# Per-hop normalisation moved into the table and layernorm blocks and split into halves, with one semaphore wait fewer per bucket in the placement scan

A Trainium2 kernel in raw Bass, reviewed for correctness before it was run.

## The reference

~~~python
import numpy as np
import jax
import jax.numpy as jnp
def _softmax(x, axis=-1):
    return jax.nn.softmax(x, axis=axis)
def _gelu(x):
    return jax.nn.gelu(x, approximate=True)
def _silu(x):
    return jax.nn.silu(x)
def _sigmoid(x):
    return jax.nn.sigmoid(x)
def _layernorm(x, axis=-1, eps=1e-05):
    m = jnp.mean(x, axis=axis, keepdims=True)
    v = jnp.var(x, axis=axis, keepdims=True)
    return (x - m) / jnp.sqrt(v + eps)
def _scatter_add(tgt, idx, src, axis=0):
    return tgt.at[idx].add(src)
def _segment_sum(src, seg, n):
    return jax.ops.segment_sum(src, seg, n)
kernel_name = 'mk_gnn_resnorm_d2_gnn_r8_558a12'
def setup_inputs(seed: int=0):
    np.random.seed(seed)
    _w = jnp.asarray
    def _rec_inputs():
        import jax
        import jax.numpy as jnp
        _gk = jax.random.key(seed)
        x = -2.02e-05 + 0.1 * jax.random.normal(jax.random.fold_in(_gk, 1), (6250, 64), jnp.float32)
        src = jax.random.randint(jax.random.fold_in(_gk, 2), (200000,), 0, 6250, jnp.int32)
        dst = jnp.minimum((6250 * jax.random.uniform(jax.random.fold_in(_gk, 3), (200000,)) ** 2.0).astype(jnp.int32), 49999)
        _o = jnp.argsort(dst, stable=True)
        src = src[_o]
        dst = dst[_o]
        edge_type_50 = jax.random.randint(jax.random.fold_in(_gk, 12), (200000,), 0, 50, jnp.int32)
        return (x, src, dst, edge_type_50)
    x, src, dst, edge_type_50 = _rec_inputs()
    def _L0_gnn_setup():
        import jax, jax.numpy as jnp
        import numpy as np
        N_HOPS = 2
        LEAKY_SLOPE = 0.2
        EPS = 1e-12
        key = jax.random.key(seed)
        k1, k2, k3, k4, k5, k6 = jax.random.split(key, 6)
        N, R, C, E = (12500, 50, 64, 125000)
        return {'entity_emb': jax.random.normal(k1, (N, C), dtype=jnp.float32) * 0.1, 'relation_emb': jax.random.normal(k2, (R, C), dtype=jnp.float32) * 0.1, 'fc_w': jax.random.normal(k3, (C, 2 * C), dtype=jnp.float32) * 0.1, 'fc_b': jax.random.normal(k4, (C,), dtype=jnp.float32) * 0.1, 'edge_index': jax.random.randint(k5, (2, E), 0, N, dtype=jnp.int64), 'edge_type': jax.random.randint(k6, (E,), 0, R, dtype=jnp.int64)}
    _L0_gnn_all = _L0_gnn_setup()
    _L0_gnn_in = {k: v for k, v in _L0_gnn_all.items() if k in ('relation_emb', 'fc_w', 'fc_b')}
    del _L0_gnn_all
    def _L1_gnn_setup():
        import jax, jax.numpy as jnp
        import numpy as np
        N_NODES = 12500
        N_EDGES = 200000
        IN_DIM = 64
        OUT_DIM = 64
        FLAT = IN_DIM * OUT_DIM
        def _gru_cell(inp, hid, w_ih, w_hh, b_ih, b_hh):
            gi = w_ih @ inp + b_ih
            gh = w_hh @ hid + b_hh
            i_r, i_z, i_n = jnp.split(gi, 3)
            h_r, h_z, h_n = jnp.split(gh, 3)
            r = jax.nn.sigmoid(i_r + h_r)
            z = jax.nn.sigmoid(i_z + h_z)
            n = jnp.tanh(i_n + r * h_n)
            return (1.0 - z) * n + z * hid
        key = jax.random.key(seed)
        ks = jax.random.split(key, 8)
        x = jax.random.normal(ks[0], (N_NODES, IN_DIM), dtype=jnp.float32)
        row = jax.random.randint(ks[1], (N_EDGES,), 0, N_NODES)
        offs = jax.random.randint(ks[2], (N_EDGES,), 1, N_NODES)
        col = (row + offs) % N_NODES
        edge_index = jnp.stack([row, col]).astype(jnp.int64)
        limit = float(np.sqrt(6.0 / (IN_DIM + OUT_DIM)))
        initial_weight = jax.random.uniform(ks[3], (IN_DIM, OUT_DIM), jnp.float32, -limit, limit)
        s = 1.0 / np.sqrt(FLAT)
        w_ih = jax.random.uniform(ks[4], (3 * FLAT, FLAT), jnp.float32, -s, s)
        w_hh = jax.random.uniform(ks[5], (3 * FLAT, FLAT), jnp.float32, -s, s)
        b_ih = jax.random.uniform(ks[6], (3 * FLAT,), jnp.float32, -s, s)
        b_hh = jax.random.uniform(ks[7], (3 * FLAT,), jnp.float32, -s, s)
        return {'x': x, 'edge_index': edge_index, 'initial_weight': initial_weight, 'w_ih': w_ih, 'w_hh': w_hh, 'b_ih': b_ih, 'b_hh': b_hh}
    _L1_gnn_all = _L1_gnn_setup()
    _L1_gnn_in = {k: v for k, v in _L1_gnn_all.items() if k in ('initial_weight', 'w_ih', 'w_hh', 'b_ih', 'b_hh')}
    del _L1_gnn_all
    return {'x': x, 'src': src, 'dst': dst, 'edge_type_50': edge_type_50, 'L0_gnn_relation_emb': _L0_gnn_in['relation_emb'], 'L0_gnn_fc_w': _L0_gnn_in['fc_w'], 'L0_gnn_fc_b': _L0_gnn_in['fc_b'], 'L1_gnn_initial_weight': _L1_gnn_in['initial_weight'], 'L1_gnn_w_ih': _L1_gnn_in['w_ih'], 'L1_gnn_w_hh': _L1_gnn_in['w_hh'], 'L1_gnn_b_ih': _L1_gnn_in['b_ih'], 'L1_gnn_b_hh': _L1_gnn_in['b_hh']}
def reference(x, src, dst, edge_type_50, L0_gnn_relation_emb, L0_gnn_fc_w, L0_gnn_fc_b, L1_gnn_initial_weight, L1_gnn_w_ih, L1_gnn_w_hh, L1_gnn_b_ih, L1_gnn_b_hh):
    import jax
    import jax.numpy as jnp
    def _L0_gnn_ref(entity_emb, relation_emb, fc_w, fc_b, edge_index, edge_type):
        import jax, jax.numpy as jnp
        import numpy as np
        N_HOPS = 2
        LEAKY_SLOPE = 0.2
        EPS = 1e-12
        N = entity_emb.shape[0]
        head, tail = (edge_index[0], edge_index[1])
        rel_e = relation_emb[edge_type]
        def agg(emb):
            a_input = jnp.concatenate([emb[head], emb[tail]], axis=-1)
            h = a_input @ fc_w.T + fc_b
            e = jnp.sum(h * rel_e, axis=-1)
            e = jnp.where(e > 0, e, LEAKY_SLOPE * e)
            m = jax.ops.segment_max(e, head, num_segments=N)
            ex = jnp.exp(e - m[head])
            denom = jax.ops.segment_sum(ex, head, num_segments=N)
            w = ex / denom[head]
            agg_emb = jax.ops.segment_sum(emb[tail] * w[:, None], head, num_segments=N)
            agg_emb = agg_emb + emb
            return agg_emb
        emb = entity_emb
        for _ in range(N_HOPS):
            emb = agg(emb)
            nrm = jnp.sqrt(jnp.sum(emb * emb, axis=-1, keepdims=True))
            emb = emb / jnp.maximum(nrm, EPS)
        return emb
    def _L1_gnn_ref(x, edge_index, initial_weight, w_ih, w_hh, b_ih, b_hh):
        import jax, jax.numpy as jnp
        import numpy as np
        N_NODES = 12500
        N_EDGES = 200000
        IN_DIM = 64
        OUT_DIM = 64
        FLAT = IN_DIM * OUT_DIM
        def _gru_cell(inp, hid, w_ih, w_hh, b_ih, b_hh):
            gi = w_ih @ inp + b_ih
            gh = w_hh @ hid + b_hh
            i_r, i_z, i_n = jnp.split(gi, 3)
            h_r, h_z, h_n = jnp.split(gh, 3)
            r = jax.nn.sigmoid(i_r + h_r)
            z = jax.nn.sigmoid(i_z + h_z)
            n = jnp.tanh(i_n + r * h_n)
            return (1.0 - z) * n + z * hid
        num_nodes = x.shape[0]
        in_dim, out_dim = initial_weight.shape
        h = initial_weight.reshape(-1)
        weight = _gru_cell(h, h, w_ih, w_hh, b_ih, b_hh).reshape(in_dim, out_dim)
        loop = jnp.arange(num_nodes, dtype=edge_index.dtype)
        row = jnp.concatenate([edge_index[0], loop])
        col = jnp.concatenate([edge_index[1], loop])
        deg = jax.ops.segment_sum(jnp.ones_like(col, dtype=x.dtype), col, num_segments=num_nodes)
        dis = jnp.where(deg > 0, jax.lax.rsqrt(jnp.maximum(deg, 1.0)), 0.0)
        norm = dis[row] * dis[col]
        xw = x @ weight
        msg = xw[row] * norm[:, None]
        out = jax.ops.segment_sum(msg, col, num_segments=num_nodes)
        return jax.nn.relu(out)
    edge_index = jnp.stack([src, dst])
    x = _layernorm(x + _L0_gnn_ref(x, L0_gnn_relation_emb, L0_gnn_fc_w, L0_gnn_fc_b, edge_index, edge_type_50), axis=-1)
    x = _layernorm(x + _L1_gnn_ref(x, edge_index, L1_gnn_initial_weight, L1_gnn_w_ih, L1_gnn_w_hh, L1_gnn_b_ih, L1_gnn_b_hh), axis=-1)
    return x
_drawn_inputs = setup_inputs
def setup_inputs(seed=0):
    import zlib
    import numpy as np
    out = dict(_drawn_inputs(seed))
    spreads = {}
    factors = {'L0_gnn_relation_emb': 3.461,
     'L0_gnn_fc_w': 4.466,
     'L0_gnn_fc_b': 5.629,
     'L1_gnn_w_hh': 2.704,
     'L1_gnn_b_ih': 8.0,
     'L1_gnn_b_hh': 8.0}
    for name, (base, spread) in spreads.items():
        noise = np.random.default_rng([zlib.crc32(name.encode()), seed]).standard_normal(out[name].shape)
        drawn = base * np.exp(spread * noise) if base else spread * noise
        out[name] = jnp.asarray(drawn.astype(out[name].dtype))
    for name, factor in factors.items():
        out[name] = (out[name] * factor).astype(out[name].dtype)
    return out
~~~

## The kernel before

This version passed the check below.

Parts that the change does not touch are left out, as marked.

~~~python
from contextlib import ExitStack
import concourse.bass as bass
from concourse import mybir
ALU = mybir.AluOpType
ACT = mybir.ActivationFunctionType
AX = mybir.AxisListType.X
F32 = mybir.dt.float32
BF16 = mybir.dt.bfloat16
I32 = mybir.dt.int32
P = 128
NODES = 125
BIG = float(2.0 ** 100)
NO_SCORE = -float(2.0 ** 97)
PAD_DST = 30000
PAD_LO = 200
KT = 4
GE = KT * P
def ds(start, n):
    return bass.ds(start, n)
def loop(eng, lo, hi, step=1):
    return eng.bass.Fori(lo, hi, step, engines=(eng.engine,), hint_back_edge=True)
def wait(eng, sem, value):
    if isinstance(value, int) and value <= 0:
        return
    eng.wait_ge(sem, value)
def wait_pool(pool, tick, sem, value):
    if isinstance(value, int) and value <= 0:
        return
    pool.wait_ge(sem, value)
    pool.sem_inc(tick, 1)
class Chain:
    def __init__(self, eng, sem, tick=None):
        self.eng, self.sem, self.tick, self.base, self.n = eng, sem, tick, 0, 0
    def __call__(self, ins):
        self.n += 1
        ins.then_inc(self.sem, 1)
        self.eng.wait_ge(self.sem, self.base + self.n)
    def mark(self, ins):
        self.n += 1
        ins.then_inc(self.sem, 1)
    def sync(self):
        self.eng.wait_ge(self.sem, self.base + self.n)
    def loop(self, hi, step, per, body):
        assert hi % step == 0
        before = self.base + self.n
# ... lines 46 to 51 left out
BLOCK_BACK = 4
# ... lines 53 to 57 left out
BLOCK_LEAD = 8
LAG = 3
UNROLL = 8
# ... lines 61 to 75 left out
PER_GROUP = 8
def gnn_kernel(nc, x, src, dst, typ, relT, fc_w, fc_b, w_ih, w_hh, h_col, h_mat, b_ih, b_hh, out):
    N, C = x.shape
    E = src.shape[0]
    R = relT.shape[1]
    NB = N // NODES
    assert NB * NODES == N and NODES <= P and NB % 10 == 0 and NB <= 64
    PS = 125
    ES = E // PS
    CUTS = [0, ES * 2 // 25, ES * 6 // 25, ES * 11 // 25, ES * 18 // 25, ES]
    HIDDEN = ES * 22 // 25
    assert PS * ES == E and all(c % 32 == 0 for c in CUTS + [HIDDEN])
    NG0 = -(-(E + NB * (GE - 1)) // GE)
    NG = -(-NG0 // 8) * 8
    T1 = NG * KT
    MIN_ROUNDS = -(-(-(-E // GE)) // UNROLL)
    NGD = -(-(-(-E // GE)) // 8) * 8
    GP = NGD // 4
    GLAST = E // GE
    TD = NGD * KT
    W = 128
    ONE, SC = C, C + 1
    FLAT = C * C
    KC = FLAT // P
    RC = 3 * FLAT // 512
    PC = KC // 4
    RING = 4
    K_HIST = 2 * (RC // 3)
    HISTS = (TD - 8) // (2 * RC - K_HIST) // 8 * 8
    AB = 2 * NB + 2
    with ExitStack() as ctx:
        def sb(name, shape, dt=F32):
            return ctx.enter_context(nc.sbuf_tensor(name, shape, dt))
        def sem(name):
            return ctx.enter_context(nc.semaphore(name))
        rec_d = nc.dram_tensor("rec_d", (P * T1, 4), I32).ap()
        tab_d = [nc.dram_tensor(f"tab{h}_d", (N, W), F32).ap() for h in range(2)]
        y_d = nc.dram_tensor("y_d", (N, C), F32).ap()
        gate_d = nc.dram_tensor("gate_d", (2 * RC, 512), F32).ap()
# ... lines 115 to 143 left out
        def scatter(pool, b, h):
            wait_pool(pool, tick, staged[h], b * 32 + 32)
            for j in range(16):
                pool.indirect_dma_start(
                    out=rec_d, out_offset=bass.IndirectOffsetOnAxis(ap=stage_row[:, h, j:j + 1], axis=0),
                    in_=stage_rec[:, h, j, :], in_offset=None).then_inc(scattered[h], 16)
        with ExitStack() as ph:
            def sb1(name, shape, dt=F32):
                return ph.enter_context(nc.sbuf_tensor(name, shape, dt))
            def ps1(name, shape, dt=F32):
                return ph.enter_context(nc.psum_tensor(name, shape, dt))
            def sem1(name):
                return ph.enter_context(nc.semaphore(name))
# ... lines 157 to 211 left out
            BY_DVE = NB // 10 // 2 * 10
# ... lines 213 to 255 left out
            def _(act):
# ... lines 257 to 262 left out
                act.wait_ge(idx_ld, 48)
                act.activation(rec[:, :, 1], idx_i[:, 1, :], ACT.Copy).then_inc(rec_rdy, 1)
                act.activation(rec[:, :, 2], idx_i[:, 2, :], ACT.Copy).then_inc(rec_rdy, 1)
                act.wait_ge(blk_rdy, 1)
                for b in range(BY_DVE, NB):
# ... lines 268 to 270 left out
                def evacuate(k, s):
                    act.wait_ge(piece_used, (k + 1) * PC)
                    act.activation(gate_row[:, s, :], ps_gate[:, s, :], ACT.Copy).then_inc(gate_cp, 1)
                    act.wait_ge(gate_cp, k + 1)
                    act.dma_start(gate_d[ds(k, 1), :], gate_row[:, s, :]).then_inc(gate_st[s], 16)
# ... lines 276 to 301 left out
            def _(pe):
# ... lines 303 to 338 left out
                for c in range(4):
                    pe.transpose(ps_t[:, 0, c * GP:(c + 1) * GP], lowest[:, c:c + 1].broadcast_to([GP, P]),
                                 ident_f[0:GP, 0:GP])
                pe.transpose(ps_t[:, 1, 0:GP], span[:].broadcast_to([GP, P]), ident_f[0:GP, 0:GP]).then_inc(lim_t, 1)
                for j in range(8):
                    count(j, j, first=(j == 0))
# ... lines 345 to 354 left out
            def _(dve):
# ... lines 356 to 403 left out
                def place(b0, n):
# ... lines 405 to 407 left out
                    def add():
                        link.mark(dve.tensor_tensor(pos[:, t], pos[:, t], cum[:, (b - 1) % 2, 0:w], ALU.add))
                    mask(0)
                    for b in range(n):
                        for_b = base[:, ds(b0 + b, 1)]
                        link.sync()
                        link.mark(dve.tensor_tensor_scan(cum[:, b % 2, 0:w], one_b[:, t], mask_2[:, b % 2, 0:w], for_b,
                                                         ALU.mult, ALU.add))
                        if b:
                            add()
                        if b + 1 < n:
                            mask(b + 1)
                        link.sync()
                        link(dve.tensor_scalar(for_b, cum[:, b % 2, w - 1:w], 1.0, None, ALU.mult))
                        link.mark(dve.tensor_tensor(cum[:, b % 2, 0:w], cum[:, b % 2, 0:w], mask_2[:, b % 2, 0:w], ALU.mult))
                    b = n
                    link.sync()
                    add()
                    link.sync()
                for c, (start, end) in enumerate(zip(CUTS, CUTS[1:])):
                    t, w = slice(start, end), end - start
                    link.loop(NB, 10, 5, place)
                    link(dve.tensor_scalar(row[:, t], pos[:, t], -1.0, None, ALU.add))
                    if c == 0:
                        dve.wait_ge(rec_rdy, 3)
                    link.mark(dve.tensor_scalar(idx_i[:, 0, t], row[:, t], P - 1, None, ALU.bitwise_and))
                    link(dve.tensor_scalar(idx_i[:, 1, t], row[:, t], 7, None, ALU.logical_shift_right))
                    dve.scalar_tensor_tensor(out=row[:, t], in0=idx_i[:, 0, t], scalar=float(T1), in1=idx_i[:, 1, t],
# ... lines 436 to 490 left out
                link(dve.tensor_scalar(n_sweeps[:], sw_f[:], 1.0, None, ALU.add))
                link(dve.scalar_tensor_tensor(out=rel_dst[:], in0=win_f[:].unsqueeze(2).broadcast_to([P, NGD, KT]),
                                              scalar=-float(NODES), in1=dst_t[:], op0=ALU.mult, op1=ALU.add))
                dve.wait_ge(hot_used, TD)
                link(dve.tensor_scalar(deg[:], ps_deg[:, 0:NB], 1.0, None, ALU.add))
                link(dve.tensor_copy(dis[:], deg[:]))
        tab = sb("tab", [P, NB, W])
        lo_e = sb("lo_e", [P, T1])
        typ_e = sb("typ_e", [P, T1])
        dst_e = sb("dst_e", [P, T1], I32)
        acc = sb("acc", [P, NB, C + 1])
        m_run = sb("m_run", [P, NB])
        a_split = sb("a_split", [P, NB, 3, R], BF16)
        cuts4 = [(b, min(b + 4, NB)) for b in range(0, NB, 4)]
        half_cut = cuts4[len(cuts4) // 2][0]
        class Project:
            def __init__(self, ph, tag, src, rhs, k, cols, ready):
                self.src, self.rhs, self.k, self.cols, self.ready = src, rhs, k, cols, ready
                self.turned = ph.enter_context(nc.sbuf_tensor(f"turned_{tag}", [P, 2, 4, P], F32))
                self.ps_e = ph.enter_context(nc.psum_tensor(f"ps_e_{tag}", [P, 2, 4, P], F32))
                self.ps_a = ph.enter_context(nc.psum_tensor(f"ps_a_{tag}", [P, 2, 4, P], F32))
                self.turned_rdy, self.copied, self.made, self.taken = (
                    ph.enter_context(nc.semaphore(f"{n}_{tag}")) for n in ("turned_rdy", "copied", "made", "taken"))
            def tensor(self, pe):
                def product(i, lo, hi):
# ... lines 516 to 520 left out
                    mm.then_inc(self.made, 1)
                for i, (lo, hi) in enumerate(cuts4):
                    pe.wait_ge(self.ready, 1 if hi <= half_cut else 2)
                    wait(pe, self.copied, i - 1)
                    for b in range(lo, hi):
                        mm = pe.transpose(self.ps_e[0:self.k, i % 2, b - lo, :], self.src[:, b, 0:self.k], ident_f[:])
                    mm.then_inc(self.turned_rdy, 1)
                    if i:
                        product(i - 1, *cuts4[i - 1])
                product(len(cuts4) - 1, *cuts4[-1])
            def scalar(self, act, take=None, then=None):
                for i, (lo, hi) in enumerate(cuts4):
                    if then and i == then[0]:
                        then[1]()
                    act.wait_ge(self.turned_rdy, i + 1)
                    wait(act, self.made, i - 1)
                    act.activation(self.turned[0:self.k, i % 2, 0:hi - lo, :], self.ps_e[0:self.k, i % 2, 0:hi - lo, :],
                                   ACT.Copy).then_inc(self.copied, 1)
                    if take and i:
                        self.take(act, take, i - 1)
                if take:
                    self.take(act, take, len(cuts4) - 1)
            def take(self, eng, take, i):
                lo, hi = cuts4[i]
                eng.wait_ge(self.made, i + 1)
                take(lo, hi, self.ps_a[:, i % 2, 0:hi - lo, 0:self.cols]).then_inc(self.taken, 1)
        class Tables:
            def __init__(self, ph, hop, rows_rdy):
                self.hop = hop
                self.a_all = ph.enter_context(nc.sbuf_tensor(f"a_all_{hop}", [P, NB, 2 * R], F32))
                self.project = Project(ph, hop, tab, p12, P, 2 * R, rows_rdy)
                self.tab_rdy, self.tab_st = (ph.enter_context(nc.semaphore(f"{n}_{hop}")) for n in ("tab_rdy", "tab_st"))
            def tensor(self, pe):
                self.project.tensor(pe)
            def scalar(self, act):
                self.project.scalar(act, lambda lo, hi, ps: act.activation(self.a_all[:, lo:hi, :], ps, ACT.Copy))
            def vector(self, dve, link):
                for half, (lo, hi) in enumerate(((0, half_cut), (half_cut, NB))):
                    dve.wait_ge(self.project.taken, len(cuts4) // 2 if half == 0 else len(cuts4))
                    a = self.a_all[:, lo:hi, 0:R]
                    dve.tensor_copy(tab[:, lo:hi, SC:SC + R], self.a_all[:, lo:hi, R:2 * R]).then_inc(self.tab_rdy, 1)
                    for j in range(3):
                        link(dve.tensor_copy(a_split[:, lo:hi, j, :], a))
                        if j < 2:
                            link(dve.tensor_tensor(a, a, a_split[:, lo:hi, j, :], ALU.subtract))
            def sync(self, sp):
                for half, (lo, hi) in enumerate(((0, half_cut), (half_cut, NB))):
                    sp.wait_ge(self.tab_rdy, half + 1)
                    sp.dma_start(tab_d[self.hop][lo * NODES:hi * NODES].rearrange("(b p) w -> p b w", p=NODES),
# ... lines 570 to 572 left out
        with ExitStack() as ph:
            def sb2(name, shape, dt=F32):
                return ph.enter_context(nc.sbuf_tensor(name, shape, dt))
            def sem2(name):
                return ph.enter_context(nc.semaphore(name))
# ... lines 578 to 586 left out
            ps_p = ph.enter_context(nc.psum_tensor("ps_p", [P, 3, 128], F32))
# ... lines 588 to 641 left out
            def _(act):
# ... lines 643 to 650 left out
                act.dma_start(h0[:], h_mat).then_inc(ld2, 16)
                act.activation(dis[:], dis[:], ACT.Sqrt).then_inc(sq_rdy, 1)
                act.wait_ge(s_rdy, 1)
                act.activation(rz[:], rz[:], ACT.Sigmoid).then_inc(rz_rdy, 1)
# ... lines 655 to 658 left out
        with ExitStack() as ph:
            rec_ld = ph.enter_context(nc.semaphore("rec_ld"))
            block = ph.enter_context(nc.Block())
            @block.sync
            def _(sp):
                sp.dma_start(rec_e[:].rearrange("p t f -> p (t f)"), rec_d.rearrange("(p t) f -> p (t f)", p=P)
                             ).then_inc(rec_ld, 16)
            @block.vector
            def _(dve):
                dve.wait_ge(rec_ld, 16)
                dve.tensor_copy(dst_e[:], rec_e[:, :, 1])
                dve.tensor_copy(lo_e[:], rec_e[:, :, 0])
            @block.scalar
            def _(act):
                act.wait_ge(rec_ld, 16)
                act.activation(typ_e[:], rec_e[:, :, 2], ACT.Copy)
        for hop in range(2):
            with ExitStack() as ph:
                def sbh(name, shape, dt=F32):
                    return ph.enter_context(nc.sbuf_tensor(f"{name}_{hop}", shape, dt))
                def psh(name, shape, dt=F32):
                    return ph.enter_context(nc.psum_tensor(f"{name}_{hop}", shape, dt))
                def semh(name):
                    return ph.enter_context(nc.semaphore(f"{name}_{hop}"))
                if hop:
                    with ExitStack() as st:
                        rows_rdy, dvt = semh("rows_rdy"), semh("dvt")
                        tables = Tables(st, hop, rows_rdy)
                        with nc.Block() as block:
                            @block.tensor
                            def _(pe):
                                tables.tensor(pe)
                            @block.scalar
                            def _(act):
                                tables.scalar(act)
                            @block.vector
                            def _(dve):
                                dve.sem_inc(rows_rdy, 2)
                                dve.memset(acc[:], 0.0)
                                dve.memset(m_run[:], NO_SCORE)
                                tables.vector(dve, Chain(dve, dvt))
                            @block.sync
                            def _(sp):
                                tables.sync(sp)
                stage_idx = sbh("stage_idx", [P, 2, 16], I32)
                rows = sbh("rows", [P, 8, KT, W])
                hot = sbh("hot", [P, 2, KT, P], BF16)
                hot_t = sbh("hot_t", [P, 2, GE], BF16)
                lower = sbh("lower", [P, 2, GE], BF16)
                picked = sbh("picked", [P, KT, R])
                s_raw = sbh("s_raw", [P, 2, KT])
                score = sbh("score", [P, 2, KT])
                masked = sbh("masked", [P, 2, GE])
                m_group = sbh("m_group", [P, 2])
                m_new = sbh("m_new", [P, 2])
                m_neg = sbh("m_neg", [P, 2])
                m_diff = sbh("m_diff", [P, 2, 2])
                alpha = sbh("alpha", [P, 2, 2])
                prob_t = sbh("prob_t", [P, 2, GE])
                prob = sbh("prob", [P, 2, GE])
                kept = sbh("kept", [P, 2, C + 1])
                inv = sbh("inv", [P, NB])
                sq = sbh("sq", [P, NB, C])
                ps_hot = psh("ps_hot", [P, 2 * GE], BF16)
                ps_x = psh("ps_x", [P, 2, 512])
                ps_s = psh("ps_s", [P, 2, GE])
                ps_p = psh("ps_p", [P, GE])
                ps_g = psh("ps_g", [P, 2, 512])
                (hot_rdy, hot_turned, hot_t_rdy, lower_rdy, x_rdy, score_rdy, s_spread, masked_rdy, exp_rdy, p_turned,
                 prob_rdy, summed, added, tick, dvh, norm_sq, norm_rdy) = map(semh, (
                     "hot_rdy", "hot_turned", "hot_t_rdy", "lower_rdy", "x_rdy", "score_rdy", "s_spread", "masked_rdy",
                     "exp_rdy", "p_turned", "prob_rdy", "summed", "added", "tick", "dvh", "norm_sq",
                     "norm_rdy"))
                dtick = semh("dtick")
                landed = [semh(f"landed{i}") for i in range(8)]
                staged = [semh(f"staged{h}") for h in range(2)]
                def live(eng):
                    return eng.value_load(n_extra[0:1, 0:1], min_val=0, max_val=NG // UNROLL - MIN_ROUNDS) + MIN_ROUNDS
                with nc.Block() as block:
                    @block.sync
                    def _(sp):
                        def half(it, h):
# ... lines 741 to 750 left out
                    def _(pool):
                        def half(it, h):
                            g0 = it * 8 + h * 4
                            wait_pool(pool, tick, summed, g0 - 7)
                            wait_pool(pool, tick, staged[h], it * 16 + 16)
                            for g in range(4):
                                if g:
                                    wait_pool(pool, tick, summed, g0 + g - 7)
                                for k in range(KT):
                                    j = g * KT + k
# ... lines 761 to 771 left out
                    def _(pe):
# ... lines 773 to 779 left out
                        def turn_prob(g, p):
                            wait(pe, exp_rdy, g + 1)
                            wait(pe, prob_rdy, g)
                            for k in range(KT):
                                mm = pe.transpose(ps_p[:, k * P:(k + 1) * P], prob_t[:, p, k * P:(k + 1) * P],
                                                  ident_f[:])
                            mm.then_inc(p_turned, 1)
                        def turn_hot(g, p):
                            wait(pe, hot_rdy, g + 1)
# ... lines 789 to 804 left out
                        def sums(g, p, u):
                            wait(pe, prob_rdy, g + 1)
                            wait(pe, added, g - 1)
                            for k in range(KT):
                                mm = pe.matmul(ps_g[:, p, 0:C + 1], lhsT=prob[:, p, k * P:(k + 1) * P],
                                               rhs=rows[:, u, k, 0:C + 1], start=(k == 0), stop=(k == KT - 1))
                            mm.then_inc(summed, 1)
                        def body(i, u, stages, block_of):
                            _, a, b, c = stages
# ... lines 814 to 825 left out
                    def _(act):
                        def body(i, u, stages, _):
                            _, a, b, c = stages
                            p = (u - 1) % 2
                            if a:
                                g = i - 1
                                wait(act, hot_turned, g + 1)
                                wait(act, x_rdy, g - 1)
                                act.activation(hot_t[:, p, :], ps_hot[:, 0:GE], ACT.Copy).then_inc(hot_t_rdy, 1)
                                wait(act, masked_rdy, g - 1)
                                act.activation(lower[:, p, :], ps_hot[:, 0:GE], ACT.Copy, bias=-BIG, scale=BIG
                                               ).then_inc(lower_rdy, 1)
                            if c:
                                g = i - 3
                                wait(act, p_turned, g + 1)
                                wait(act, summed, g - 1)
                                act.activation(prob[:, p, :], ps_p[:], ACT.Copy).then_inc(prob_rdy, 1)
                            if b:
                                g, q = i - 2, 1 - p
                                wait(act, masked_rdy, g + 1)
                                wait(act, p_turned, g - 1)
                                act.activation(prob_t[:, q, :], masked[:, q, :], ACT.Exp, bias=m_neg[:, q:q + 1])
                                wait(act, added, g - 1)
                                act.activation(alpha[:, q, :], m_diff[:, q, :], ACT.Exp).then_inc(exp_rdy, 1)
                        pipelined(act, live(act) * UNROLL, body)
                        act.wait_ge(norm_sq, 1)
                        act.activation(inv[:], inv[:], ACT.Sqrt).then_inc(norm_rdy, 1)
                    @block.vector
                    def _(dve):
                        link = Chain(dve, dvh)
                        def body(i, u, stages, block_of):
                            z, a, b, c = stages
                            if b:
                                g, p = i - 2, u % 2
                                bb = block_of(2)
                                wait(dve, lower_rdy, g + 1)
                                wait(dve, exp_rdy, g - 1)
                                wait(dve, s_spread, g + 1)
                                dve.sem_inc(dtick, 1)
                                link.mark(dve.tensor_tensor_reduce(masked[:, p, :], lower[:, p, :], ps_s[:, p, :], 1.0,
                                                                   -3e38, ALU.add, ALU.max, m_group[:, p:p + 1]))
                            def one_hot(k, last=False):
                                if z:
                                    ins = dve.tensor_scalar(hot[:, u % 2, k, :], iota_b[:, 0:P],
                                                            lo_e[:, ds(i * KT + k, 1)], None, ALU.is_equal)
                                    if last:
                                        ins.then_inc(hot_rdy, 1)
                            if z:
                                wait(dve, hot_turned, i - 1)
# ... lines 875 to 891 left out
                            if a:
# ... lines 893 to 902 left out
                                dve.scalar_tensor_tensor(out=score[:, q, :], in0=s_raw[:, q, :], scalar=0.2,
                                                         in1=s_raw[:, q, :], op0=ALU.mult, op1=ALU.max
                                                         ).then_inc(score_rdy, 1)
                            if c:
                                g, q = i - 3, (u - 3) % 2
                                sums_of = acc[:, ds(block_of(3), 1), :].rearrange("p a c -> p (a c)")
                                wait(dve, summed, g + 1)
                                wait(dve, added, g)
                                link(dve.tensor_scalar(kept[:, q, :], sums_of, alpha[:, q, 0:1], None, ALU.mult))
                                dve.scalar_tensor_tensor(out=sums_of, in0=ps_g[:, q, 0:C + 1], scalar=alpha[:, q, 1:2],
                                                         in1=kept[:, q, :], op0=ALU.mult, op1=ALU.add
                                                         ).then_inc(added, 1)
                        n = live(dve) * UNROLL
                        pipelined(dve, n, body, group_block, NB - 1, link)
                        emb = tab[:, :, 0:C]
                        dve.wait_ge(added, n)
                        link(dve.tensor_scalar(inv[:], acc[:, :, C], 0.5, None, ALU.max))
                        link(dve.reciprocal(inv[:], inv[:]))
                        link(dve.tensor_tensor(sq[:], acc[:, :, 0:C], inv[:].unsqueeze(2).broadcast_to([P, NB, C]), ALU.mult))
                        link(dve.tensor_tensor(emb, emb, sq[:], ALU.add))
                        link(dve.tensor_tensor(sq[:], emb, emb, ALU.mult))
                        link(dve.tensor_reduce(inv[:], sq[:], AX, ALU.add))
                        dve.tensor_scalar(inv[:], inv[:], 1e-24, None, ALU.max).then_inc(norm_sq, 1)
                        dve.wait_ge(norm_rdy, 1)
                        link(dve.reciprocal(inv[:], inv[:]))
                        link(dve.tensor_tensor(emb, emb, inv[:].unsqueeze(2).broadcast_to([P, NB, C]), ALU.mult))
                        dve.sem_inc(dtick, 1)
        with ExitStack() as ph:
            def sbl(name, shape, dt=F32):
                return ph.enter_context(nc.sbuf_tensor(name, shape, dt))
            def psl(name, shape, dt=F32):
                return ph.enter_context(nc.psum_tensor(name, shape, dt))
            def seml(name):
                return ph.enter_context(nc.semaphore(name))
            y = sbl("y", [P, NB, C])
            total = sbl("total", [P, AB, C])
            cen = acc[:, :, 0:C]
            ssq = tab[:, :, 0:C]
            mean = sbl("mean", [P, NB])
            var = sbl("var", [P, NB])
# ... lines 943 to 946 left out
            def layernorm(dve, link, n, lo=0, hi=NB):
                def wide(v):
                    return v[:, lo:hi].unsqueeze(2).broadcast_to([P, hi - lo, C])
                link(dve.tensor_reduce(mean[:, lo:hi], x0[:, lo:hi], AX, ALU.add))
                link(dve.tensor_scalar(mean[:, lo:hi], mean[:, lo:hi], 1.0 / C, None, ALU.mult))
                link(dve.tensor_tensor(cen[:, lo:hi], x0[:, lo:hi], wide(mean), ALU.subtract))
                link(dve.tensor_tensor(ssq[:, lo:hi], cen[:, lo:hi], cen[:, lo:hi], ALU.mult))
                link(dve.tensor_reduce(var[:, lo:hi], ssq[:, lo:hi], AX, ALU.add))
                dve.tensor_scalar(var[:, lo:hi], var[:, lo:hi], 1.0 / C, 1e-5, ALU.mult, ALU.add).then_inc(var_rdy, 1)
                dve.wait_ge(sd_rdy, n)
                link(dve.reciprocal(var[:, lo:hi], var[:, lo:hi]))
                link(dve.tensor_tensor(x0[:, lo:hi], cen[:, lo:hi], wide(var), ALU.mult))
            def root(act, n, lo=0, hi=NB):
                act.wait_ge(var_rdy, n)
                act.activation(var[:, lo:hi], var[:, lo:hi], ACT.Sqrt).then_inc(sd_rdy, 1)
            halves = ((0, half_cut), (half_cut, NB))
            with ExitStack() as st:
                x_rdy, y_rdy, y_st, dvy = map(seml, ("x_rdy", "y_rdy", "y_st", "dvy"))
                times_w = Project(st, "y", x0, weight, C, C, x_rdy)
                with nc.Block() as block:
                    @block.vector
                    def _(dve):
                        link = Chain(dve, dvy)
                        left = iter(range(len(cuts4)))
                        spare = iter(range(len(cuts4) // 2 - 1))
                        def take_next():
                            i = next(left, None)
                            if i is not None:
                                times_w.take(dve, lambda lo, hi, ps: dve.tensor_tensor(
                                    y[:, lo:hi, :], ps, dis[:, lo:hi].unsqueeze(2).broadcast_to([P, hi - lo, C]), ALU.mult), i)
                        def woven(ins):
                            link(ins)
                            if next(spare, None) is not None:
                                take_next()
                        for n, (lo, hi) in enumerate(halves):
                            step = woven if n else link
                            step(dve.tensor_tensor(x0[:, lo:hi], x0[:, lo:hi], tab[:, lo:hi, 0:C], ALU.add))
                            layernorm(dve, step, n + 1, lo, hi)
                            dve.sem_inc(x_rdy, 1)
                        for i in cuts4:
                            take_next()
                        dve.memset(total[:], 0.0)
                    @block.scalar
                    def _(act):
                        root(act, 1, *halves[0])
                        times_w.scalar(act, then=(len(cuts4) // 2, lambda: root(act, 2, *halves[1])))
                    @block.tensor
                    def _(pe):
                        times_w.tensor(pe)
                    @block.sync
                    def _(sp):
                        for half, (lo, hi) in enumerate(halves):
                            sp.wait_ge(times_w.taken, len(cuts4) // 2 if half == 0 else len(cuts4))
                            sp.dma_start(y_d[lo * NODES:hi * NODES].rearrange("(b p) w -> p b w", p=NODES), y[0:NODES, lo:hi, :]
                                         ).then_inc(y_st, 16)
                        sp.wait_ge(y_st, 32)
            ps_g = psl("ps_gy", [P, 2, 512])
            near_rdy, summed, added, tick, dvl, fin_rdy, out_st = map(seml, (
                "near_rdy", "summed_y", "added_y", "tick_y", "dvl", "fin_rdy", "out_st"))
            staged = [seml(f"staged_y{h}") for h in range(2)]
            landed = [seml(f"landed_y{i}") for i in range(4)]
            dtick_l = seml("dtick_l")
            AHEAD = 5
            with nc.Block() as block:
                @block.sync
                def _(sp):
                    sweeps = sp.value_load(n_sweeps[0:1, 0:1], min_val=1, max_val=NB // 2 + 1)
                    with loop(sp, 0, sweeps) as w:
                        with loop(sp, 0, NGD // 8) as it:
                            for h in range(2):
                                sp.wait_ge(summed, w * NGD + it * 8 + (h * 4 - 4 + AHEAD))
                                sp.dma_start(stage_idx[:, h, :], src_cols[:, ds(it * 8 + h * 4, 4), :]
                                             .rearrange("p g k -> p (g k)")).then_inc(staged[h], 16)
# ... lines 1020 to 1025 left out
                def _(pool):
                    sweeps = pool.value_load(n_sweeps[0:1, 0:1], min_val=1, max_val=NB // 2 + 1)
                    with loop(pool, 0, sweeps) as w:
                        with loop(pool, 0, NGD // 8) as it:
                            for h in range(2):
                                f0 = w * NGD + it * 8 + h * 4
                                wait_pool(pool, tick, summed, f0 - 3 + AHEAD)
                                wait_pool(pool, tick, staged[h], (w * (NGD // 8) + it) * 16 + 16)
                                for g in range(4):
                                    if g:
                                        wait_pool(pool, tick, summed, f0 + g - 3 + AHEAD)
                                    for k in range(KT):
                                        j = g * KT + k
# ... lines 1039 to 1043 left out
                def _(pe):
                    pe.sem_inc(summed, AHEAD)
                    sweeps = pe.value_load(n_sweeps[0:1, 0:1], min_val=1, max_val=NB // 2 + 1)
                    with loop(pe, 0, sweeps) as w:
                        with loop(pe, 0, NGD - 3, 4) as i0:
                            for u in range(4):
                                f = w * NGD + i0 + u
                                pe.wait_ge(landed[u], (w * NGD + i0) * 16 + 64)
                                pe.wait_ge(near_rdy, f + 1)
                                pe.wait_ge(added, f - 1 + AHEAD)
                                for j in range(2):
                                    for k in range(KT):
                                        mm = pe.matmul(ps_g[0:NODES, u % 2, j * C:(j + 1) * C],
                                                       lhsT=near[:, u % 2, k, j * NODES:(j + 1) * NODES],
                                                       rhs=rows[:, u, k, :], start=(k == 0), stop=(k == KT - 1))
                                mm.then_inc(summed, 1)
                @block.vector
                def _(dve):
# ... lines 1062 to 1064 left out
                    def windows(i, f, u):
                        dve.wait_ge(summed, f - 1 + AHEAD)
                        for k in range(KT):
                            ins = dve.tensor_scalar(near[:, u % 2, k, :], iota_f[:, 0:2 * NODES], rel_dst[:, ds(i, 1), k],
                                                    None, ALU.is_equal)
                        ins.then_inc(near_rdy, 1)
                    def add(i, f, w, u):
                        first = dve.value_load(window0[0:1, ds(i, 1)], min_val=0, max_val=NB - 1)
                        t = total[0:NODES, ds(first + w * 2, 2), :]
                        dve.wait_ge(summed, f + 1 + AHEAD)
                        dve.wait_ge(added, f + AHEAD)
                        dve.tensor_tensor(t, t, ps_g[0:NODES, u % 2, 0:2 * C].rearrange("p (j c) -> p j c", j=2), ALU.add).then_inc(added, 1)
                    with loop(dve, 0, sweeps) as w:
                        f0 = w * NGD
# ... lines 1079 to 1103 left out
def kernel(**inputs):
# ... lines 1105 to 1121 left out
    args = [nc.dram_tensor(k, v.shape, mybir.dt.from_np(v.dtype), kind="ExternalInput").ap() for k, v in arrays.items()]
    out = nc.dram_tensor("out", a["x"].shape, F32, kind="ExternalOutput").ap()
# ... lines 1124 to 1127 left out
~~~

## The change

The end-of-hop work (divide by the softmax denominator, add the embedding, L2-normalise) ran as one serial piece after each hop's edge loop. It becomes `finish`/`norm_root`, run on two halves of the node blocks inside the block that follows, so TensorE can transpose and project the first half while VectorE finishes the second. `sq` disappears because `acc` is reused in place, `inv` becomes a kernel-wide buffer, and `then` becomes a dictionary so ScalarE can take its square roots between cuts. In the placement scan, the carry copy into `base` no longer waits for its own completion before the masking multiply is issued.

~~~diff
--- before.py
+++ after.py
@@ -417,9 +417,9 @@
                             add()
                         if b + 1 < n:
                             mask(b + 1)
                         link.sync()
-                        link(dve.tensor_scalar(for_b, cum[:, b % 2, w - 1:w], 1.0, None, ALU.mult))
+                        link.mark(dve.tensor_scalar(for_b, cum[:, b % 2, w - 1:w], 1.0, None, ALU.mult))
                         link.mark(dve.tensor_tensor(cum[:, b % 2, 0:w], cum[:, b % 2, 0:w], mask_2[:, b % 2, 0:w], ALU.mult))
                     b = n
                     link.sync()
                     add()
@@ -499,8 +499,9 @@
         typ_e = sb("typ_e", [P, T1])
         dst_e = sb("dst_e", [P, T1], I32)
         acc = sb("acc", [P, NB, C + 1])
         m_run = sb("m_run", [P, NB])
+        inv = sb("inv", [P, NB])
         a_split = sb("a_split", [P, NB, 3, R], BF16)
         cuts4 = [(b, min(b + 4, NB)) for b in range(0, NB, 4)]
         half_cut = cuts4[len(cuts4) // 2][0]
         class Project:
@@ -527,12 +528,12 @@
                     mm.then_inc(self.turned_rdy, 1)
                     if i:
                         product(i - 1, *cuts4[i - 1])
                 product(len(cuts4) - 1, *cuts4[-1])
-            def scalar(self, act, take=None, then=None):
+            def scalar(self, act, take=None, then={}):
                 for i, (lo, hi) in enumerate(cuts4):
-                    if then and i == then[0]:
-                        then[1]()
+                    if i in then:
+                        then[i]()
                     act.wait_ge(self.turned_rdy, i + 1)
                     wait(act, self.made, i - 1)
                     act.activation(self.turned[0:self.k, i % 2, 0:hi - lo, :], self.ps_e[0:self.k, i % 2, 0:hi - lo, :],
                                    ACT.Copy).then_inc(self.copied, 1)
@@ -551,10 +552,10 @@
                 self.project = Project(ph, hop, tab, p12, P, 2 * R, rows_rdy)
                 self.tab_rdy, self.tab_st = (ph.enter_context(nc.semaphore(f"{n}_{hop}")) for n in ("tab_rdy", "tab_st"))
             def tensor(self, pe):
                 self.project.tensor(pe)
-            def scalar(self, act):
-                self.project.scalar(act, lambda lo, hi, ps: act.activation(self.a_all[:, lo:hi, :], ps, ACT.Copy))
+            def scalar(self, act, then={}):
+                self.project.scalar(act, lambda lo, hi, ps: act.activation(self.a_all[:, lo:hi, :], ps, ACT.Copy), then)
             def vector(self, dve, link):
                 for half, (lo, hi) in enumerate(((0, half_cut), (half_cut, NB))):
                     dve.wait_ge(self.project.taken, len(cuts4) // 2 if half == 0 else len(cuts4))
                     a = self.a_all[:, lo:hi, 0:R]
@@ -671,8 +672,27 @@
             @block.scalar
             def _(act):
                 act.wait_ge(rec_ld, 16)
                 act.activation(typ_e[:], rec_e[:, :, 2], ACT.Copy)
+        norm_sq, norm_rdy = sem("norm_sq"), sem("norm_rdy")
+        halves = ((0, half_cut), (half_cut, NB))
+        def finish(dve, step, n, lo, hi):
+            def wide(v):
+                return v[:, lo:hi].unsqueeze(2).broadcast_to([P, hi - lo, C])
+            emb, sq = tab[:, lo:hi, 0:C], acc[:, lo:hi, 0:C]
+            step(dve.tensor_scalar(inv[:, lo:hi], acc[:, lo:hi, C], 0.5, None, ALU.max))
+            step(dve.reciprocal(inv[:, lo:hi], inv[:, lo:hi]))
+            step(dve.tensor_tensor(sq, sq, wide(inv), ALU.mult))
+            step(dve.tensor_tensor(emb, emb, sq, ALU.add))
+            step(dve.tensor_tensor(sq, emb, emb, ALU.mult))
+            step(dve.tensor_reduce(inv[:, lo:hi], sq, AX, ALU.add))
+            dve.tensor_scalar(inv[:, lo:hi], inv[:, lo:hi], 1e-24, None, ALU.max).then_inc(norm_sq, 1)
+            dve.wait_ge(norm_rdy, n)
+            step(dve.reciprocal(inv[:, lo:hi], inv[:, lo:hi]))
+            step(dve.tensor_tensor(emb, emb, wide(inv), ALU.mult))
+        def norm_root(act, n, lo, hi):
+            act.wait_ge(norm_sq, n)
+            act.activation(inv[:, lo:hi], inv[:, lo:hi], ACT.Sqrt).then_inc(norm_rdy, 1)
         for hop in range(2):
             with ExitStack() as ph:
                 def sbh(name, shape, dt=F32):
                     return ph.enter_context(nc.sbuf_tensor(f"{name}_{hop}", shape, dt))
@@ -689,15 +709,19 @@
                             def _(pe):
                                 tables.tensor(pe)
                             @block.scalar
                             def _(act):
-                                tables.scalar(act)
+                                norm_root(act, 1, *halves[0])
+                                tables.scalar(act, {3: lambda: norm_root(act, 2, *halves[1])})
                             @block.vector
                             def _(dve):
-                                dve.sem_inc(rows_rdy, 2)
+                                link = Chain(dve, dvt)
+                                for n, (lo, hi) in enumerate(halves):
+                                    finish(dve, link, n + 1, lo, hi)
+                                    dve.sem_inc(rows_rdy, 1)
                                 dve.memset(acc[:], 0.0)
                                 dve.memset(m_run[:], NO_SCORE)
-                                tables.vector(dve, Chain(dve, dvt))
+                                tables.vector(dve, link)
                             @block.sync
                             def _(sp):
                                 tables.sync(sp)
                 stage_idx = sbh("stage_idx", [P, 2, 16], I32)
@@ -716,20 +740,17 @@
                 alpha = sbh("alpha", [P, 2, 2])
                 prob_t = sbh("prob_t", [P, 2, GE])
                 prob = sbh("prob", [P, 2, GE])
                 kept = sbh("kept", [P, 2, C + 1])
-                inv = sbh("inv", [P, NB])
-                sq = sbh("sq", [P, NB, C])
                 ps_hot = psh("ps_hot", [P, 2 * GE], BF16)
                 ps_x = psh("ps_x", [P, 2, 512])
                 ps_s = psh("ps_s", [P, 2, GE])
                 ps_p = psh("ps_p", [P, GE])
                 ps_g = psh("ps_g", [P, 2, 512])
                 (hot_rdy, hot_turned, hot_t_rdy, lower_rdy, x_rdy, score_rdy, s_spread, masked_rdy, exp_rdy, p_turned,
-                 prob_rdy, summed, added, tick, dvh, norm_sq, norm_rdy) = map(semh, (
+                 prob_rdy, summed, added, tick, dvh) = map(semh, (
                      "hot_rdy", "hot_turned", "hot_t_rdy", "lower_rdy", "x_rdy", "score_rdy", "s_spread", "masked_rdy",
-                     "exp_rdy", "p_turned", "prob_rdy", "summed", "added", "tick", "dvh", "norm_sq",
-                     "norm_rdy"))
+                     "exp_rdy", "p_turned", "prob_rdy", "summed", "added", "tick", "dvh"))
                 dtick = semh("dtick")
                 landed = [semh(f"landed{i}") for i in range(8)]
                 staged = [semh(f"staged{h}") for h in range(2)]
                 def live(eng):
@@ -847,10 +868,8 @@
                                 act.activation(prob_t[:, q, :], masked[:, q, :], ACT.Exp, bias=m_neg[:, q:q + 1])
                                 wait(act, added, g - 1)
                                 act.activation(alpha[:, q, :], m_diff[:, q, :], ACT.Exp).then_inc(exp_rdy, 1)
                         pipelined(act, live(act) * UNROLL, body)
-                        act.wait_ge(norm_sq, 1)
-                        act.activation(inv[:], inv[:], ACT.Sqrt).then_inc(norm_rdy, 1)
                     @block.vector
                     def _(dve):
                         link = Chain(dve, dvh)
                         def body(i, u, stages, block_of):
@@ -913,20 +932,9 @@
                                                          in1=kept[:, q, :], op0=ALU.mult, op1=ALU.add
                                                          ).then_inc(added, 1)
                         n = live(dve) * UNROLL
                         pipelined(dve, n, body, group_block, NB - 1, link)
-                        emb = tab[:, :, 0:C]
                         dve.wait_ge(added, n)
-                        link(dve.tensor_scalar(inv[:], acc[:, :, C], 0.5, None, ALU.max))
-                        link(dve.reciprocal(inv[:], inv[:]))
-                        link(dve.tensor_tensor(sq[:], acc[:, :, 0:C], inv[:].unsqueeze(2).broadcast_to([P, NB, C]), ALU.mult))
-                        link(dve.tensor_tensor(emb, emb, sq[:], ALU.add))
-                        link(dve.tensor_tensor(sq[:], emb, emb, ALU.mult))
-                        link(dve.tensor_reduce(inv[:], sq[:], AX, ALU.add))
-                        dve.tensor_scalar(inv[:], inv[:], 1e-24, None, ALU.max).then_inc(norm_sq, 1)
-                        dve.wait_ge(norm_rdy, 1)
-                        link(dve.reciprocal(inv[:], inv[:]))
-                        link(dve.tensor_tensor(emb, emb, inv[:].unsqueeze(2).broadcast_to([P, NB, C]), ALU.mult))
                         dve.sem_inc(dtick, 1)
         with ExitStack() as ph:
             def sbl(name, shape, dt=F32):
                 return ph.enter_context(nc.sbuf_tensor(name, shape, dt))
@@ -958,39 +966,43 @@
                 link(dve.tensor_tensor(x0[:, lo:hi], cen[:, lo:hi], wide(var), ALU.mult))
             def root(act, n, lo=0, hi=NB):
                 act.wait_ge(var_rdy, n)
                 act.activation(var[:, lo:hi], var[:, lo:hi], ACT.Sqrt).then_inc(sd_rdy, 1)
-            halves = ((0, half_cut), (half_cut, NB))
             with ExitStack() as st:
                 x_rdy, y_rdy, y_st, dvy = map(seml, ("x_rdy", "y_rdy", "y_st", "dvy"))
                 times_w = Project(st, "y", x0, weight, C, C, x_rdy)
                 with nc.Block() as block:
                     @block.vector
                     def _(dve):
                         link = Chain(dve, dvy)
                         left = iter(range(len(cuts4)))
-                        spare = iter(range(len(cuts4) // 2 - 1))
                         def take_next():
                             i = next(left, None)
                             if i is not None:
                                 times_w.take(dve, lambda lo, hi, ps: dve.tensor_tensor(
                                     y[:, lo:hi, :], ps, dis[:, lo:hi].unsqueeze(2).broadcast_to([P, hi - lo, C]), ALU.mult), i)
-                        def woven(ins):
-                            link(ins)
-                            if next(spare, None) is not None:
-                                take_next()
+                        def weave(takes):
+                            spare = iter(range(takes))
+                            def step(ins):
+                                link(ins)
+                                if next(spare, None) is not None:
+                                    take_next()
+                            return step
                         for n, (lo, hi) in enumerate(halves):
-                            step = woven if n else link
+                            finish(dve, weave(2) if n else link, 3 + n, lo, hi)
+                            step = weave(len(cuts4) // 2 - 3) if n else link
                             step(dve.tensor_tensor(x0[:, lo:hi], x0[:, lo:hi], tab[:, lo:hi, 0:C], ALU.add))
                             layernorm(dve, step, n + 1, lo, hi)
                             dve.sem_inc(x_rdy, 1)
                         for i in cuts4:
                             take_next()
                         dve.memset(total[:], 0.0)
                     @block.scalar
                     def _(act):
+                        norm_root(act, 3, *halves[0])
                         root(act, 1, *halves[0])
-                        times_w.scalar(act, then=(len(cuts4) // 2, lambda: root(act, 2, *halves[1])))
+                        times_w.scalar(act, then={2: lambda: norm_root(act, 4, *halves[1]),
+                                                  len(cuts4) // 2: lambda: root(act, 2, *halves[1])})
                     @block.tensor
                     def _(pe):
                         times_w.tensor(pe)
                     @block.sync
~~~

## The check

The check is the build for the chip, then a run in the instruction-level simulator with its race detector on. The run must end, and the outputs must be finite and agree with the reference within bounds. The ways it can end:

A. it passes
B. a data race: two accesses to the same memory (SBUF, PSUM or DRAM) that nothing orders, a PSUM bank conflict among them
C. a semaphore race: a wait that different increments can meet, or an increment or clear that is not ordered with a wait and can change what the wait sees
D. deadlock or hang: instructions wait on each other for ever, whether the build finds the cycle, the simulator stops, or the run times out
E. NaN or inf turns up in an output or on the way
F. wrong values: finite, but they differ from the reference by more than the check allows
G. a read of memory that was never written or still holds another tile's data, or an access out of bounds
H. the build refuses the kernel: no space, an operand or instruction that the hardware rules do not allow, or a check of the builder such as low-precision accumulation
I. the chip stops the program with an error

## The review, before the run

**Placement scan (least trusted).** `link.mark(dve.tensor_scalar(for_b, cum[:, b % 2, w - 1:w], ...))` is now followed directly by a multiply that overwrites `cum[:, b % 2, 0:w]`.
- The pair is write-after-read on one in-order VectorE queue. The copy's one-element read is issued before the multiply starts.
- The Trainium skill's VectorE page records stale data only for same-engine read-after-write, and the multiply does not read `for_b`.
- The next reader of that `base` column is the next chunk's scan, many `link.sync()` calls later. Column b+1, which the next scan reads, is a different one.
- `mark` and `link` both add one to `n` and to the semaphore, so five increments per bucket still match `link.loop(NB, 10, 5, place)`. The next `link.sync()` covers both instructions.
- The remaining risk is a detector that demands a semaphore even for same-queue write-after-read. No visible line shows it accepting such a pair.

**Halves.** NB = 50 gives 13 cuts, `half_cut` = 24 and halves (0,24) and (24,50). Six cuts have `hi <= 24`.

**Hop 1 table block.**
- Each `dve.sem_inc(rows_rdy, 1)` follows a linked final multiply, so PE sees finished embeddings at counts 1 and 2.
- PE reads `tab` blocks below 24 while VectorE writes blocks 24 and up, so the ranges are disjoint.
- ScalarE reaches `i == 3` needing only `made` ≥ 2, all from first-half cuts. It then waits for `norm_sq` ≥ 2, which VectorE reaches with no help beyond the first `norm_root`. There is no cycle.
- `memset(acc)` follows both `finish` calls, whose last reads of `acc` are linked.
- Overwriting `tab[:, lo:hi, SC:SC + R]` still waits for `taken`, which follows PE's reads.

**norm_sq and norm_rdy.** There are four increments each, at n = 1, 2, 3, 4. Each `finish` blocks on `norm_rdy` ≥ n before the next can increment, so no wait can be met by the wrong increment. Both are allocated at kernel level and stay live through hop 1 and the final phase.

**Final block.**
- ScalarE order is root 3, layernorm root 1, cuts 0 and 1, root 4, cuts 2 to 5, layernorm root 2. VectorE's order matches.
- `weave(2)` takes cuts 0 and 1 before `norm_sq` reaches 4. Take 1 needs product 1, which needs `copied` = 2, and both copies precede ScalarE's stop at `i == 2`.
- `weave(len(cuts4) // 2 - 3)` gives 3 more takes, cuts 2 to 4. Product 4 is issued after the transposes of cut 5 (blocks 20 to 23), so `x_rdy` = 1 suffices.
- Product 5 would need `x_rdy` = 2, and no take asks for it early. The total of five early takes is unchanged. The closing loop takes the remaining eight, so `taken` ends at 13.

**In-place reuse.** `sq` is `acc[:, lo:hi, 0:C]`, and the denominator column C is read first. Layernorm later overwrites only its own half of `acc` and `tab`, so the second `finish` still sees intact sums.

**Hop block end.** `dve.wait_ge(added, n)` remains and is carried by `dve.sem_inc(dtick, 1)`. The last ScalarE results are consumed through `summed` and `added` before that wait completes.

**Space and operands.** The global `inv` adds 200 bytes per partition outside the hops, and each hop loses 12,800. PSUM use is unchanged. The strided views of `acc` and `tab` have the shapes layernorm already used, and every operand starts at partition 0.

**Numerics and initialisation.** The arithmetic is the same sequence on the same values. The 0.5 floor and the 1e-24 clamp are kept, and `inv` is written before every read.

**Python.** The default `then={}` is never mutated. Visible callers pass dictionaries or nothing, and `halves` is defined before both uses.

Chances: A 64%, B 26%, C 2%, D 3%, E 1%, F 1%, G 1%, H 2%, I 0%.

Forecast: A.

## The result

The version failed with a data race.

~~~text
RaceCondition: Single-core race (core 0)
WRITE(cum) without proper synchronization with prior op READ(cum) which is DVE instruction #53, but this WRITE is only synchronized with DVE instructions through #52.
Prior Instruction I-2479 : DVE TensorScalarPtr wait:S[dv]>=R[DVE_tmp_2476] out=[dt.float32@base_set:R[DVE_tmp_2467][[50, 125], [1, 1]]] in=[dt.float32@cum_set+127:[[896, 125], [1, 1]], 1] op0=AluOpType.mult reverse0=False op1=AluOpType.bypass reverse1=False apply_transpose=False is_tensor_scalar_addr=False is_scalar_tensor_tensor=False is_tensor_tensor_scan=False negate_second_output=False  update:S[dv]++1
Current Instruction I-2480 : DVE TensorTensor out=[dt.float32@cum_set:[[896, 125], [1, 128]]] in=[dt.float32@cum_set:[[896, 125], [1, 128]], dt.bfloat16@mask_2_set:[[896, 125], [1, 128]]] op=AluOpType.mult  update:S[dv]++1
~~~

## The repair

A later version passed the same check. Against the failing version:

~~~diff
--- before.py
+++ after.py
@@ -412,19 +412,19 @@
                         for_b = base[:, ds(b0 + b, 1)]
                         link.sync()
                         link.mark(dve.tensor_tensor_scan(cum[:, b % 2, 0:w], one_b[:, t], mask_2[:, b % 2, 0:w], for_b,
                                                          ALU.mult, ALU.add))
                         if b:
                             add()
                         if b + 1 < n:
                             mask(b + 1)
                         link.sync()
-                        link.mark(dve.tensor_scalar(for_b, cum[:, b % 2, w - 1:w], 1.0, None, ALU.mult))
+                        link(dve.tensor_scalar(for_b, cum[:, b % 2, w - 1:w], 1.0, None, ALU.mult))
                         link.mark(dve.tensor_tensor(cum[:, b % 2, 0:w], cum[:, b % 2, 0:w], mask_2[:, b % 2, 0:w], ALU.mult))
                     b = n
                     link.sync()
                     add()
                     link.sync()
                 for c, (start, end) in enumerate(zip(CUTS, CUTS[1:])):
                     t, w = slice(start, end), end - start
                     link.loop(NB, 10, 5, place)
                     link(dve.tensor_scalar(row[:, t], pos[:, t], -1.0, None, ALU.add))
~~~

## Why

The fault is in `place`, where the change turned one `link` into `link.mark`. Two adjacent VectorE instructions are involved:

- `link.mark(dve.tensor_scalar(for_b, cum[:, b % 2, w - 1:w], 1.0, None, ALU.mult))` reads the last scanned column, to carry the running position into `base`.
- `link.mark(dve.tensor_tensor(cum[:, b % 2, 0:w], cum[:, b % 2, 0:w], mask_2[:, b % 2, 0:w], ALU.mult))` then overwrites all `w` columns of the same slot, column `w - 1` included.

`Chain.mark` attaches an increment and emits no wait. `Chain.__call__` does the same and then runs `self.eng.wait_ge(self.sem, self.base + self.n)`. The `link.sync()` above the copy covers the scan, `add()` and `mask(b + 1)`. It comes before the copy, so it cannot cover the copy. After the change no wait stands between the read and the write.

The message matches this.

- E = 200000 and PS = 125 give ES = 1600, so `CUTS[1]` is 1600 * 2 // 25 = 128 and the first chunk has w = 128.
- The prior instruction reads `cum_set+127` with one element on 125 partitions. That is column w - 1 of slot 0, an even bucket of that chunk.
- It carries `wait:S[dv]>=R[DVE_tmp_2476]`, the preceding `link.sync()`.
- The current instruction writes `[1, 128]` from `cum_set`, columns 0 to 127, and shows no wait of its own.

Hence the write is ordered after VectorE instructions through #52 while the read is #53. The two instructions share one column per partition. Which trip of the loop instruction #53 belongs to is not counted out here.

The old form's wait can look removable because the multiply does not use `for_b`. Between these two instructions it covered one hazard: the copy's read of column `w - 1` had to finish before the multiply replaced it. Both forms add one to `n` and to the semaphore, so the five increments per bucket given to `link.loop(NB, 10, 5, place)` hold in either version. The fault is a missing wait, not a wrong count.

The repair puts `link(...)` back on the copy, and that is all of it. The multiply can then be issued only after the copy's increment has arrived. For the model the check uses, this is a real ordering and not a relabelling. The loop pays for it with one same-engine wait per bucket.

The rest of the change has nothing to do with the failure. The halved `finish` and `norm_root`, the kernel-wide `inv`, the use of `acc` in place of `sq`, the dictionary `then` and the re-divided takes all remain in the version that passed.

Some things are not settled. One pair is reported, and nothing shows how the detector treats other same-queue write-after-read pairs. Whether the faulty version's values would have agreed with the reference was not run.

## On a chip

Harm on a chip is not shown: the copy reads one element per partition and is issued first, while the multiply reaches column `w - 1` last, after at least 127 earlier elements, so the old value would probably already have been read. The Trainium skill's page "VectorE: DVE Perf Modes" reports stale data between unsynchronised VectorE instructions for read-after-write and gives no measurement for write-after-read. That it is harmless is therefore an inference from the code, and only the checker is seen to object.

## The review in hindsight

The review named the right pair, called it the least trusted place, gave B 26%, and still chose A.

The step that went wrong is the trust put in "The pair is write-after-read on one in-order VectorE queue. The copy's one-element read is issued before the multiply starts." Issue order was taken as enough. In this kernel ordering is expressed by semaphore increments at completion and by waits on them, and after the change no wait on the copy's increment stands before the multiply.

The support offered, that stale data is recorded only for read-after-write, speaks of what was measured on silicon. It does not say what the race detector accepts. The review conceded this in "No visible line shows it accepting such a pair", so the doubt was left open when the forecast was made.

The review's own finding that the multiply does not read `for_b`, and that the next reader of that `base` column is many syncs away, pointed to the answer. If the removed wait protected no use of `for_b`, the overlap on `cum[:, b % 2, w - 1:w]` was what it protected. `Chain`, a class through which an engine waits on its own increments, pointed the same way.

The findings on the halves, `norm_sq` and `norm_rdy`, the takes, and the reuse of `acc` agree with the passing version, which keeps all of them.

## What to carry to other kernels

When a wait between two instructions of one engine is removed, list every overlap it covered, including a later write over bytes that the earlier instruction only reads. A result that nobody needs soon does not make the wait spare, because the source operand may be about to be overwritten. In this check an in-order queue did not order such a VectorE pair; a wait on the reader's completion increment did.
